# A change to a kernel

A Trainium2 kernel in Tile. Each change is traced through the code before it is run; then its result is given, and at the end why.

## The inputs

From the reference program:

~~~python
kernel_name = 'mk_adj_resnorm_d4_adj_256_214e18'
~~~

The reference program's inputs, by name, type and shape:

~~~text
x: float32 [4096, 256]
adj: int32 [4096, 4096]
L0_gnn_W: float32 [256, 256]
L0_gnn_a_src: float32 [4, 64]
L0_gnn_a_dst: float32 [4, 64]
L1_gnn_W: float32 [4, 256, 64]
L1_gnn_a: float32 [4, 128, 1]
L2_gnn_W1: float32 [256, 256]
L2_gnn_b1: float32 [256]
L2_gnn_W2: float32 [256, 256]
L2_gnn_b2: float32 [256]
L2_gnn_W3: float32 [256, 256]
L2_gnn_b3: float32 [256]
L2_gnn_a: float32 [2, 256]
L3_gnn_W: float32 [256, 256]
L3_gnn_a: float32 [512, 1]
L3_gnn_fc_W: float32 [512, 256]
~~~

## The kernel

This version passes the check below. Lines that stand in the diff are not repeated here, as marked.

~~~python
# ... lines 1 to 12 stand in the diff
PSUM = bass.MemoryType.PSUM
DRAM = bass.MemoryType.DRAM
P = 128
N = 4096
# ... lines 17 to 51 stand in the diff
        return ap.rearrange("(t p) f -> p t f", p=P)
    def load_vec(col, vec):
        with nc.allow_non_contiguous_dma(reason="a short vector onto the partitions"):
            nc.sync.dma_start(out=col, in_=vec.rearrange("(p o) -> p o", o=1))
    def score_weights(wext, c0, nat, ablk, ncol):
        w = work.tile([P, KT, F], F32, name="work")
        nc.sync.dma_start(out=w, in_=to_tiles(nat))
        for m in range(KT):
            pw = psum_misc()
            for k in range(KT):
                nc.tensor.matmul(pw[:, :ncol], w[:, k, m * P:(m + 1) * P], ablk[:, k, :],
# ... lines 63 to 78 stand in the diff
    def weights1():
        a = ins["a1"]
        return weights_heads4(ins["W1T"], ins["W1"], lambda h: a[h, :64], lambda h: a[h, 64:])
    def weights2():
        H = 2
        wext = wpool.tile([P, KT, F + 8], F32, name="wext")
        nc.sync.dma_start(out=wext[:, :, :F], in_=to_tiles(ins["W23T"]))
        brow = small.tile([1, F + 2 * H], F32, name="brow")
        nc.sync.dma_start(out=brow[:, :F], in_=ins["b23"].rearrange("(o f) -> o f", o=1))
        for n, (w, b) in enumerate((("W21", "b21"), ("W22", "b22"))):
            ablk = small.tile([P, KT, H], F32, name=f"ablk2_{n}")
            nc.vector.memset(ablk, 0.0)
            for h in range(H):
                load_vec(ablk[:, h, h:h + 1], ins["a2"][h, n * P:(n + 1) * P])
            score_weights(wext, F + n * H, ins[w], ablk, H)
            bcol = small.tile([P, KT], F32, name=f"bcol_{n}")
            for k in range(KT):
                load_vec(bcol[:, k:k + 1], ins[b][k * P:(k + 1) * P])
            pb = psum_misc()
            for k in range(KT):
                nc.tensor.matmul(pb[:1, :H], bcol[:, k:k + 1], ablk[:, k, :],
                                 start=(k == 0), stop=(k == KT - 1))
# ... lines 101 to 349 stand in the diff
    import concourse.tile as _tile
    from concourse import mybir as _mybir
    from concourse.bass_utils import run_bass_kernel_spmd as _run
# ... lines 353 to 359 stand in the diff
        "a0d": a["L0_gnn_a_dst"],
        "W1": a["L1_gnn_W"].transpose(0, 2, 1).reshape(F, F),
        "W1T": a["L1_gnn_W"].transpose(1, 0, 2).reshape(F, F),
        "a1": a["L1_gnn_a"].reshape(4, 128),
        "W21": a["L2_gnn_W1"],
        "b21": a["L2_gnn_b1"],
        "W22": a["L2_gnn_W2"],
        "b22": a["L2_gnn_b2"],
        "W23T": a["L2_gnn_W3"].T,
        "b23": a["L2_gnn_b3"],
        "a2": a["L2_gnn_a"],
        "W3T": a["L3_gnn_W"].T,
        "a3": a["L3_gnn_a"].reshape(2 * F),
        "fc3": a["L3_gnn_fc_W"],
    }
    nc = _bacc.Bacc("TRN2", target_bir_lowering=False, num_devices=1)
    arrays, ins = {}, {}
    for name, v in laid.items():
        v = _np.ascontiguousarray(v)
        arrays[f"in_{name}_dram"] = v
        ins[name] = nc.dram_tensor(f"in_{name}_dram", v.shape, _mybir.dt.from_np(v.dtype),
                                   kind="ExternalInput").ap()
    out = nc.dram_tensor("out_0_dram", (N, F), F32, kind="ExternalOutput").ap()
    with _tile.TileContext(nc) as tc:
        kernel_body(tc, ins, out)
    r = _run(nc, [arrays], core_ids=[0])
    return r.results[0]["out_0_dram"]
~~~

## The check

Each version is built for the chip and then run in the instruction-level simulator with its race detector on. The run must end, and the outputs must be finite and agree with the reference within bounds. A version can fail by a data race, a semaphore race, a deadlock, NaN or inf, wrong values, a read of memory that it has not written, or a refusal by the build. The simulator fills memory that was never written with NaN and refuses most reads of bytes that still belong to an earlier tile. Tile gives a tile its slot at its first write; tiles of one tag take their slots in the order in which the code first writes them, while other ready work may be reordered; a deadlock over slots is found when the kernel is built.

## Change 1, to the kernel above

~~~diff
--- before.py
+++ after.py
@@ -1,12 +1,15 @@
 from contextlib import ExitStack
 import concourse.bass as bass
 import concourse.tile as tile
-from concourse import bass_isa, mybir
+from concourse import mybir
 from concourse.masks import make_identity
 from concourse._compat import with_exitstack
 F32 = mybir.dt.float32
+BF16 = mybir.dt.bfloat16
+FP8 = mybir.dt.float8e4
 I32 = mybir.dt.int32
 I8 = mybir.dt.int8
+U8 = mybir.dt.uint8
 AF = mybir.ActivationFunctionType
 ALU = mybir.AluOpType
 AX = mybir.AxisListType
@@ -17,35 +20,47 @@
 F = 256
 NT = N // P
 KT = F // P
+BT = 4
+W = BT * P
+NB = NT // BT
+JG = 8
 NEG_SLOPE = 0.2
 SLOPE = 1.0 - NEG_SLOPE
 EPS = 1e-5
 BANK = 512
-FLOOR = 32.0
-BLK = 8 * P
+SHIFT = 40.0
+ONE = 56.0
+H4, D4 = 4, 64
+C4 = D4 + 1
+VW = 2 * C4 * 3
 @with_exitstack
 def kernel_body(ctx: ExitStack, tc: tile.TileContext, ins: dict, out: bass.AP):
     nc = tc.nc
     const = ctx.enter_context(tc.tile_pool(name="const", bufs=1))
-    wpool = ctx.enter_context(tc.tile_pool(name="w", bufs=1))
+    wpool = ctx.enter_context(tc.tile_pool(name="w", bufs=2))
+    once = ctx.enter_context(tc.tile_pool(name="once", bufs=1))
+    srows = ctx.enter_context(tc.tile_pool(name="srows", bufs=5))
     small = ctx.enter_context(tc.tile_pool(name="small", bufs=1))
-    work = ctx.enter_context(tc.tile_pool(name="work", bufs=4))
+    node = ctx.enter_context(tc.tile_pool(name="node", bufs=2))
+    vpool = ctx.enter_context(tc.tile_pool(name="v", bufs=1))
+    mkpool = ctx.enter_context(tc.tile_pool(name="mk", bufs=6))
+    work = ctx.enter_context(tc.tile_pool(name="work", bufs=3))
+    mpool = ctx.enter_context(tc.tile_pool(name="m", bufs=3))
     xio = ctx.enter_context(tc.tile_pool(name="xio", bufs=2))
-    mpool = ctx.enter_context(tc.tile_pool(name="m", bufs=1))
-    ypool = ctx.enter_context(tc.tile_pool(name="y", bufs=1))
     dram = ctx.enter_context(tc.tile_pool(name="xs", bufs=1, space=DRAM))
-    pacc = ctx.enter_context(tc.tile_pool(name="pacc", bufs=4, space=PSUM))
-    prow = ctx.enter_context(tc.tile_pool(name="prow", bufs=1, space=PSUM))
+    pacc = ctx.enter_context(tc.tile_pool(name="pacc", bufs=6, space=PSUM))
     pmisc = ctx.enter_context(tc.tile_pool(name="pmisc", bufs=2, space=PSUM))
     ident = const.tile([P, P], F32, name="ident")
     make_identity(nc, ident)
     ones = const.tile([1, P], F32, name="ones")
     nc.vector.memset(ones, 1.0)
-    mask = const.tile([P, NT, N], I8, name="mask")
-    def load_adj(raw, j, i0):
-        cols = slice(i0, i0 + raw.shape[1])
-        nc.sync.dma_start(out=raw, in_=ins["adjT"][j * P:(j + 1) * P, cols])
-        nc.vector.tensor_scalar(mask[:, j, cols], raw, 0.0, None, op0=ALU.not_equal)
+    mhalf = const.tile([P, BT], F32, name="mhalf")
+    nc.vector.memset(mhalf, -0.5)
+    maskD = dram.tile([NB, P, NT, W], U8, name="maskD")
+    xD = [None] + [dram.tile([N, F], F32, name=f"x{n}") for n in (1, 2, 3)]
+    sD = [dram.tile([NB, 16, P], F32, name=f"s{n}") for n in range(4)]
+    vD = [None, dram.tile([H4, P, NT, VW], BF16, name="v1"),
+          dram.tile([2, P, 16, 258], F32, name="v2"), dram.tile([4, P, 16, F + 1], F32, name="v3")]
     def psum_misc():
         return pmisc.tile([P, BANK], F32, name="pm")
     def to_tiles(ap):
@@ -63,16 +78,15 @@
                                  start=(k == 0), stop=(k == KT - 1))
             nc.vector.tensor_copy(wext[:, m, c0:c0 + ncol], pw[:, :ncol])
     def weights_heads4(wT, nat, src, dst):
-        H, D = 4, 64
         wext = wpool.tile([P, KT, F + 8], F32, name="wext")
         nc.sync.dma_start(out=wext[:, :, :F], in_=to_tiles(wT))
-        ablk = small.tile([P, KT, 2 * H], F32, name="ablk")
+        ablk = small.tile([P, KT, 2 * H4], F32, name="ablk")
         nc.vector.memset(ablk, 0.0)
-        for h in range(H):
-            r = slice((h % 2) * D, (h % 2) * D + D)
+        for h in range(H4):
+            r = slice((h % 2) * D4, (h % 2) * D4 + D4)
             load_vec(ablk[r, h // 2, h:h + 1], src(h))
-            load_vec(ablk[r, h // 2, H + h:H + h + 1], dst(h))
-        score_weights(wext, F, nat, ablk, 2 * H)
+            load_vec(ablk[r, h // 2, H4 + h:H4 + h + 1], dst(h))
+        score_weights(wext, F, nat, ablk, 2 * H4)
         return wext, None
     def weights0():
         return weights_heads4(ins["W0T"], ins["W0"], lambda h: ins["a0s"][h], lambda h: ins["a0d"][h])
@@ -101,249 +115,300 @@
             nc.vector.tensor_copy(brow[:, F + n * H:F + (n + 1) * H], pb[:1, :H])
         return wext, brow
     def weights3():
-        wext = wpool.tile([P, KT, F + 8], F32, name="wext")
+        wext = once.tile([P, KT, 2 * F + 2], F32, name="wext3")
+        fc = to_tiles(ins["fc3"])
+        for n in range(2):
+            nc.sync.dma_start(out=wext[:, :, 2 + n * F:2 + (n + 1) * F], in_=fc[:, n * KT:(n + 1) * KT, :])
         ablk = small.tile([P, KT, 2], F32, name="ablk3")
         for n in range(2):
             for k in range(KT):
                 load_vec(ablk[:, k, n:n + 1], ins["a3"][(n * KT + k) * P:(n * KT + k + 1) * P])
         score_weights(wext, 0, ins["W3T"], ablk, 2)
-        nc.vector.tensor_copy(wext[:, :, F + 0:F + 3:2], wext[:, :, 0:2])
-        nc.vector.tensor_scalar(wext[:, :, F + 1:F + 4:2], wext[:, :, 0:2], -1.0, None, op0=ALU.mult)
         return wext, None
-    def project(x_src, wext, brow, H, last):
-        V = 2 if last else H
-        D = F if last else F // H
-        w = D + 1
-        vals = const.tile([P, NT, 4 * 65], F32, name="vals")
-        heads = 1 if last else H
-        vh = vals[:, :, :heads * w].rearrange("p t (h w) -> p t h w", w=w)
-        nc.vector.memset(vh[:, :, :, D], 1.0)
-        sd = small.tile([P, NT, 2 * V], F32, name="sd")
-        lo = F if last else 0
-        n = F + 2 * V - lo
-        for t in range(NT):
-            rows_t = x_src[t * P:(t + 1) * P, :]
-            if last:
-                xt = vals[:, t, :F]
+    class Nodes:
+        def __init__(self, n, weights):
+            self.n = n
+            self.H = (4, 4, 2, 1)[n]
+            self.wext, self.brow = weights
+            H = self.H
+            self.d = node.tile([P, NT, 4], F32, name="d")
+            self.e = node.tile([P, NT, 4], F32, name="e")
+            self.g = node.tile([P, NT, 4], F32, name="g")
+            if n == 0:
+                self.home()
+        def home(self):
+            n = self.n
+            if n < 2:
+                self.v = [vpool.tile([P, NT, VW], BF16, name=f"v{h}") for h in range(H4)]
+            elif n == 2:
+                self.v = [vpool.tile([P, 16, 258], F32, name=f"v{t}") for t in range(2)]
             else:
-                xt = xio.tile([P, F], F32, name="xt")
-            nc.sync.dma_start(out=xt, in_=rows_t)
-            pt = psum_misc()
-            for k in range(KT):
-                nc.tensor.transpose(pt[:, k * P:(k + 1) * P], xt[:, k * P:(k + 1) * P], ident)
-            xT = xio.tile([P, 4, P], F32, name="xT")
-            nc.vector.tensor_copy(xT[:, :KT, :], pt[:, :F].rearrange("p (k i) -> p k i", k=KT))
-            pp = psum_misc()
-            for k in range(KT):
-                nc.tensor.matmul(pp[:, :n], xT[:, k, :], wext[:, k, lo:F + 2 * V],
-                                 start=(k == 0), stop=(k == KT - 1 and brow is None))
-            if brow is not None:
-                nc.tensor.matmul(pp[:, :n], ones, brow, start=False, stop=True)
-            if not last:
-                nc.scalar.copy(vh[:, t, :, :D], pp[:, :F].rearrange("p (h d) -> p h d", h=H))
-            nc.vector.tensor_copy(sd[:, t, :], pp[:, n - 2 * V:n])
-        return vals, sd, V, D
-    def node_terms(sd, V, last):
-        ext = small.tile([P, 2, V], F32, name="ext")
-        by_head = sd[:, :, V:].rearrange("p t v -> p v t")
-        nc.vector.tensor_reduce(ext[:, 0, :], by_head, AX.X, ALU.max)
-        nc.vector.tensor_reduce(ext[:, 1, :], by_head, AX.X, ALU.min)
-        nc.vector.tensor_scalar(ext[:, 1, :], ext[:, 1, :], -1.0, None, op0=ALU.mult)
-        top = small.tile([P, 2, V], F32, name="top")
-        nc.gpsimd.partition_all_reduce(top, ext, P, bass_isa.ReduceOp.max)
-        dd = small.tile([P, NT, V], F32, name="dd")
-        up = small.tile([P, NT, V], F32, name="up")
-        base = small.tile([P, NT, V], F32, name="base")
-        low = small.tile([P, NT, V], F32, name="low")
-        edge = small.tile([P, NT, V], F32, name="edge")
-        for v in range(V):
-            s, d = sd[:, :, v], sd[:, :, V + v]
-            dmax, minus_dmin = top[:, 0, v:v + 1], top[:, 1, v:v + 1]
-            nc.vector.tensor_scalar(dd[:, :, v], d, dmax, None, op0=ALU.subtract)
-            nc.vector.tensor_scalar(up[:, :, v], d, minus_dmin, None, op0=ALU.add)
-            nc.vector.tensor_scalar(base[:, :, v], s, dmax, SLOPE, op0=ALU.add, op1=ALU.mult)
-            nc.vector.tensor_scalar(low[:, :, v], s, minus_dmin, SLOPE, op0=ALU.subtract, op1=ALU.mult)
-            neg = last and v == 1
-            nc.vector.tensor_scalar(edge[:, :, v], dd[:, :, v], NEG_SLOPE, 0.0 if neg else -FLOOR,
-                                    op0=ALU.mult, op1=ALU.add)
-        nc.scalar.activation(edge, edge, AF.Exp)
-        return dd, up, base, low, edge
-    class Row:
-        def __init__(self, blk, NI, v, terms, neg):
-            self.blk, self.NI, self.v, self.terms, self.neg = blk, NI, v, terms, neg
-            self.j = 0
-        def neighbours(self, upto):
-            cols = slice(self.blk * self.NI * P, (self.blk + 1) * self.NI * P)
-            up = self.terms[1]
-            if self.j == 0:
-                self.m = mpool.tile([P, BLK], F32, name="m")
-            m = self.m[:, :self.NI * P]
-            while self.j < upto:
-                j, self.j = self.j, self.j + 1
-                upj = up[:, j, self.v:self.v + 1]
-                if j == 0:
-                    nc.vector.tensor_scalar(m, mask[:, j, cols], upj, None, op0=ALU.mult)
+                self.v = [vpool.tile([P, 16, F + 1], F32, name=f"v{t}") for t in (2, 3, 0, 1)]
+            if n == 0:
+                return
+            last = NT - BT
+            for t, v in enumerate(self.v):
+                if n == 1:
+                    nc.sync.dma_start(out=v[:, :last, :], in_=vD[1][t, :, :last, :])
                 else:
-                    nc.vector.scalar_tensor_tensor(m, mask[:, j, cols], upj, m, op0=ALU.mult, op1=ALU.max)
-        def finish(self):
-            tiles = slice(self.blk * self.NI, (self.blk + 1) * self.NI)
-            base, low = (x[:, tiles, self.v] for x in self.terms[2:4])
-            c = xio.tile([P, 8], F32, name="c")
-            for it in range(0, self.NI, 4):
+                    k = 16 if t % 2 == 0 else 12
+                    nc.sync.dma_start(out=v[:, :k, :], in_=vD[n][t, :, :k, :])
+        def project(self, x, blk):
+            n, H = self.n, self.H
+            stay = n == 0 or blk == NB - 1
+            sblk = xio.tile([P, 4, BT], F32, name="sblk")
+            for it in range(BT):
+                j = blk * BT + it
                 pt = psum_misc()
-                for q in range(4):
-                    nc.tensor.transpose(pt[:, q * P:(q + 1) * P],
-                                        self.m[:, (it + q) * P:(it + q + 1) * P], ident)
-                nc.vector.tensor_reduce(c[:, it:it + 4], pt.rearrange("p (q j) -> p q j", q=4),
-                                        AX.X, ALU.max)
-            c = c[:, :self.NI]
-            rho = xio.tile([P, 8], F32, name="rho")[:, :self.NI]
-            nc.vector.scalar_tensor_tensor(rho, c, SLOPE, low, op0=ALU.mult, op1=ALU.add)
-            if self.neg:
-                nc.vector.tensor_scalar(rho, rho, 0.0, None, op0=ALU.min)
+                for k in range(KT):
+                    nc.tensor.transpose(pt[:, k * P:(k + 1) * P], x[:, it, k * P:(k + 1) * P], ident)
+                xT = xio.tile([P, KT, P], F32, name="xT")
+                nc.scalar.copy(xT, pt[:, :F].rearrange("p (k i) -> p k i", k=KT))
+                def product(c0, c1):
+                    pp = psum_misc()
+                    for k in range(KT):
+                        nc.tensor.matmul(pp[:, :c1 - c0], xT[:, k, :], self.wext[:, k, c0:c1],
+                                         start=(k == 0), stop=(k == KT - 1 and self.brow is None))
+                    if self.brow is not None:
+                        nc.tensor.matmul(pp[:, :c1 - c0], ones, self.brow, start=False, stop=True)
+                    return pp
+                if n < 2:
+                    pp = product(0, F + 2 * H)
+                    self.terms(pp[:, F:F + H], pp[:, F + H:F + 2 * H], sblk, j, it)
+                    self.split(pp, j, stay)
+                elif n == 2:
+                    pp = product(0, F + 2 * H)
+                    self.terms(pp[:, F:F + H], pp[:, F + H:F + 2 * H], sblk, j, it)
+                    t, jt = divmod(j, 16)
+                    dst = self.v[t][:, jt, :] if stay else xio.tile([P, 258], F32, name="st")
+                    d2 = dst.rearrange("p (h c) -> p h c", h=2)
+                    nc.scalar.copy(d2[:, :, :P], pp[:, :F].rearrange("p (h c) -> p h c", h=2))
+                    nc.gpsimd.memset(d2[:, :, P:], 1.0)
+                    if not stay:
+                        nc.sync.dma_start(out=vD[2][t, :, jt, :], in_=dst)
+                else:
+                    t, jt = divmod(j, 16)
+                    for sign in range(2):
+                        pp = product(0 if sign == 0 else 2 + F, 2 + F if sign == 0 else 2 + 2 * F)
+                        c0 = 2 if sign == 0 else 0
+                        if sign == 0:
+                            self.terms(pp[:, 0:1], pp[:, 1:2], sblk, j, it)
+                        tt = 2 * sign + t
+                        dst = self.v[tt][:, jt, :] if stay else xio.tile([P, F + 1], F32, name="st")
+                        nc.scalar.copy(dst[:, :F], pp[:, c0:c0 + F])
+                        nc.gpsimd.memset(dst[:, F:], 1.0)
+                        if not stay:
+                            nc.sync.dma_start(out=vD[3][tt, :, jt, :], in_=dst)
+            tiles = slice(blk * BT, (blk + 1) * BT)
+            if n < 2:
+                nc.scalar.activation(self.g[:, tiles, :], sblk.rearrange("p h t -> p t h"), AF.Exp, scale=-SLOPE)
+            elif n == 2:
+                nc.scalar.activation(self.e[:, tiles, :H], self.d[:, tiles, :H], AF.Exp, scale=NEG_SLOPE,
+                                     bias=self.cshift(NEG_SLOPE))
             else:
-                nc.vector.tensor_scalar(rho, rho, FLOOR, None, op0=ALU.max)
-            self.r = xio.tile([P, 8], F32, name="r")
-            nc.vector.tensor_sub(self.r[:, :self.NI], base, rho)
-        def on_every_partition(self):
-            pr = prow.tile([P, BLK], F32, name="pr")
-            for it in range(self.NI):
-                nc.tensor.transpose(pr[:, it * P:(it + 1) * P],
-                                    self.r[:, it:it + 1].to_broadcast([P, P]), ident)
-            return pr
-    def attend(row, following, vals, c0, w, each_j):
-        blk, NI, v, neg = row.blk, row.NI, row.v, row.neg
-        dd, _, _, _, edge = row.terms
-        W = NI * P
-        pr = row.on_every_partition()
-        values_stationary = w <= P
-        per = min(BANK // w, 4)
-        banks = [pacc.tile([P, BANK], F32, name="acc") for _ in range(-(-NI // per))]
-        for j in range(NT):
-            each_j(j)
-            p = work.tile([P, BLK], F32, name="work")
-            nc.scalar.activation(p[:, :W], pr[:, :W], AF.Exp, bias=dd[:, j, v:v + 1])
-            nc.vector.scalar_tensor_tensor(p[:, :W], p[:, :W], edge[:, j, v:v + 1],
-                                           mask[:, j, blk * W:(blk + 1) * W],
-                                           op0=ALU.min if neg else ALU.max, op1=ALU.min)
-            v_j = vals[:, j, c0:c0 + w]
-            if values_stationary:
-                for n, bank in enumerate(banks):
-                    nc.tensor.matmul(bank[:w, :], v_j, p[:, n * BANK:(n + 1) * BANK],
-                                     start=(j == 0), stop=(j == NT - 1))
+                nc.scalar.activation(self.e[:, tiles, 0], self.d[:, tiles, 0], AF.Exp, scale=NEG_SLOPE,
+                                     bias=self.cshift(NEG_SLOPE))
+                nc.scalar.activation(self.e[:, tiles, 1], self.d[:, tiles, 1], AF.Exp, scale=NEG_SLOPE,
+                                     bias=self.cshift(-NEG_SLOPE))
+            rows = H * BT
+            ps = psum_misc()
+            nc.tensor.transpose(ps[:rows, :P], sblk[:, :H, :].rearrange("p h t -> p (h t)"), ident)
+            srow = xio.tile([16, P], F32, name="srow")
+            nc.vector.tensor_copy(srow[:rows, :], ps[:rows, :P])
+            nc.sync.dma_start(out=sD[n][blk, :rows, :], in_=srow[:rows, :])
+        def cshift(self, slope):
+            key = f"c{'p' if slope > 0 else 'n'}"
+            if not hasattr(tc, "_gat_" + key):
+                c = const.tile([P, 1], F32, name=key)
+                nc.vector.memset(c, -SHIFT * SLOPE if slope > 0 else SHIFT * SLOPE)
+                setattr(tc, "_gat_" + key, c)
+            return getattr(tc, "_gat_" + key)
+        def terms(self, s, d, sblk, j, it):
+            n, H = self.n, self.H
+            if n < 2:
+                nc.vector.tensor_copy(sblk[:, :, it], s)
+                nc.vector.tensor_copy(self.d[:, j, :], d)
+                nc.vector.tensor_scalar(self.e[:, j, :], d, -1.0, None, op0=ALU.mult)
+                return
+            nc.vector.tensor_scalar(sblk[:, :H, it], s, SLOPE, None, op0=ALU.mult)
+            nc.vector.tensor_scalar(self.d[:, j, :H], d, -SHIFT, None, op0=ALU.add)
+            if n == 3:
+                nc.vector.tensor_scalar(self.d[:, j, 1:2], d, -1.0, SHIFT, op0=ALU.mult, op1=ALU.add)
+        def split(self, pp, j, stay):
+            V = xio.tile([P, H4, 2, C4], F32, name="V")
+            for u, slope in enumerate((1.0, NEG_SLOPE)):
+                nc.scalar.activation(V[:, :, u, D4], pp[:, F + H4:F + 2 * H4], AF.Exp, scale=slope)
+            nc.vector.tensor_tensor(V[:, :, :, :D4],
+                                    pp[:, :F].rearrange("p (h o c) -> p h o c", h=H4, o=1).to_broadcast([P, H4, 2, D4]),
+                                    V[:, :, :, D4:].to_broadcast([P, H4, 2, D4]), op=ALU.mult)
+            Vh = V.rearrange("p h u c -> p h (u c)")
+            parts = xio.tile([P, H4, 3, 2 * C4], BF16, name="parts")
+            nc.scalar.copy(parts[:, :, 0, :], Vh)
+            nc.gpsimd.tensor_tensor(Vh, Vh, parts[:, :, 0, :], op=ALU.subtract)
+            nc.vector.tensor_copy(parts[:, :, 1, :], Vh)
+            nc.gpsimd.tensor_tensor(parts[:, :, 2, :], Vh, parts[:, :, 1, :], op=ALU.subtract)
+            if stay:
+                for h in range(H4):
+                    nc.scalar.copy(self.v[h][:, j, :].rearrange("p (c a) -> p a c", a=3), parts[:, h, :, :])
             else:
-                for it in range(NI):
-                    k = it % per
-                    nc.tensor.matmul(banks[it // per][:, k * w:(k + 1) * w],
-                                     p[:, it * P:(it + 1) * P], v_j,
-                                     start=(j == 0 and k == 0), stop=(j == NT - 1),
-                                     skip_group_check=True)
-            if following is not None:
-                following.neighbours(min(NT, (j + 1) * NT // (NT - 4)))
-                if j == NT - 2:
-                    following.finish()
-        if values_stationary:
-            for n, bank in enumerate(banks):
-                at = xio.tile([w, BANK], F32, name="xT")
-                nc.scalar.copy(at, bank[:w, :])
-                banks[n] = psum_misc()
-                for k in range(per):
-                    nc.tensor.transpose(banks[n][:, k * w:(k + 1) * w], at[:, k * P:(k + 1) * P],
-                                        ident[:w, :w])
-        slots = [banks[it // per][:, (it % per) * w:(it % per + 1) * w] for it in range(NI)]
-        rec = xio.tile([P, 8], F32, name="rec")
-        for n, bank in enumerate(banks):
-            k = min(per, NI - n * per)
-            sums = bank[:, :k * w].rearrange("p (s w) -> p s w", w=w)[:, :, w - 1]
-            nc.vector.reciprocal(rec[:, n * per:n * per + k], sums)
-        return slots, rec
-    def all_rows(NI, V, terms, last):
-        rows = [Row(blk, NI, v, terms, last and v == 1) for blk in range(NT // NI) for v in range(V)]
-        rows[0].neighbours(NT)
-        rows[0].finish()
+                st = xio.tile([P, H4, VW], BF16, name="st")
+                nc.scalar.copy(st.rearrange("p h (c a) -> p h a c", a=3), parts)
+                nc.sync.dma_start(out=vD[self.n][:, :, j, :].rearrange("h p c -> p h c"), in_=st)
+    def masks(n, blk):
+        tiles = []
+        for g in range(NT // JG):
+            mk = mkpool.tile([P, JG, W], U8, name="mk")
+            js = slice(g * JG, (g + 1) * JG)
+            if n == 0:
+                for q in range(0, JG, 2):
+                    raw = work.tile([P, 2, W], I32, name="work")
+                    nc.sync.dma_start(out=raw, in_=ins["adjB"][blk, :, g * JG + q:g * JG + q + 2, :])
+                    nc.gpsimd.tensor_scalar(mk[:, q:q + 2, :], raw, ONE, 0.0, op0=ALU.mult, op1=ALU.add)
+                nc.sync.dma_start(out=maskD[blk, :, js, :], in_=mk)
+            else:
+                nc.sync.dma_start(out=mk, in_=maskD[blk, :, js, :])
+            tiles.append(mk)
+        return tiles
+    def words(ap):
+        return ap.rearrange("p j i -> p (j i)").bitcast(I32)
+    def rows_everywhere(n, blk, H):
+        rows = []
+        for h in range(H):
+            sb = srows.tile([P, W], F32, name="sb")
+            src = sD[n][blk, h * BT:(h + 1) * BT, :].rearrange("k p -> (k p)")
+            nc.sync.dma_start(out=sb, in_=src.partition_broadcast(P))
+            rows.append(sb)
         return rows
-    def norm_store(y, blk, NI, dst):
-        mv = xio.tile([P, 8, 2], F32, name="mv")
-        for it in range(NI):
-            st = xio.tile([P, 6], F32, name="st")
+    def load_rows(n, blk):
+        y = xio.tile([P, BT, F], F32, name="y")
+        src = ins["x"] if n == 0 else xD[n]
+        nc.sync.dma_start(out=y, in_=to_tiles(src[blk * W:(blk + 1) * W, :]))
+        return y
+    def norm(y):
+        mv = xio.tile([P, BT, 2], F32, name="mv")
+        for it in range(BT):
+            st = xio.tile([P, 6], F32, name="bst")
             nc.vector.bn_stats(st, y[:, it, :])
             nc.vector.bn_aggr(mv[:, it, :], st)
-        rstd = xio.tile([P, 8], F32, name="rstd")
-        nc.vector.tensor_scalar(rstd[:, :NI], mv[:, :NI, 1], EPS, None, op0=ALU.add)
-        nc.scalar.activation(rstd[:, :NI], rstd[:, :NI], AF.Sqrt)
-        nc.vector.reciprocal(rstd[:, :NI], rstd[:, :NI])
-        for it in range(NI):
+        rstd = xio.tile([P, BT], F32, name="rstd")
+        nc.vector.tensor_scalar(rstd, mv[:, :, 1], EPS, None, op0=ALU.add)
+        nc.gpsimd.tensor_tensor(rstd, rstd, mhalf, op=ALU.pow)
+        for it in range(BT):
             nc.vector.tensor_scalar(y[:, it, :], y[:, it, :], mv[:, it, 0:1], rstd[:, it:it + 1],
                                     op0=ALU.subtract, op1=ALU.mult)
-        nc.sync.dma_start(out=to_tiles(dst[blk * NI * P:(blk + 1) * NI * P, :]), in_=y)
-    def layer(x_src, x_dst, H, weights, each_j=lambda blk, v, j: None):
-        NI = 8
-        wext, brow = weights
-        vals, sd, V, D = project(x_src, wext, brow, H, False)
-        rows = all_rows(NI, H, node_terms(sd, V, False), False)
-        for n, row in enumerate(rows):
-            blk, h = row.blk, row.v
-            if h == 0:
-                y = ypool.tile([P, NI, F], F32, name="y")
-                nc.sync.dma_start(out=y, in_=to_tiles(x_src[blk * NI * P:(blk + 1) * NI * P, :]))
-            following = rows[n + 1] if n + 1 < len(rows) else None
-            slots, rec = attend(row, following, vals, h * (D + 1), D + 1, lambda j: each_j(blk, h, j))
-            for it in range(NI):
-                yh = y[:, it, h * D:(h + 1) * D]
-                nc.vector.scalar_tensor_tensor(yh, slots[it][:, :D], rec[:, it:it + 1], yh,
-                                               op0=ALU.mult, op1=ALU.add)
-            if h == H - 1:
-                norm_store(y, blk, NI, x_dst)
-    def last_layer(x_src, x_dst, weights, fcw):
-        NI = 4
-        wext, brow = weights
-        vals, sd, V, D = project(x_src, wext, brow, 1, True)
-        rows = all_rows(NI, V, node_terms(sd, V, True), True)
-        for n, row in enumerate(rows):
-            blk, v = row.blk, row.v
-            if v == 0:
-                hb = ypool.tile([P, 2, NI, F], F32, name="y")
-            following = rows[n + 1] if n + 1 < len(rows) else None
-            slots, rec = attend(row, following, vals, 0, F + 1, lambda j: None)
-            for it in range(NI):
-                nc.vector.tensor_scalar(hb[:, v, it, :], slots[it][:, :F], rec[:, it:it + 1],
-                                        -1.0 if v else 1.0, op0=ALU.mult, op1=ALU.mult)
-            if v == 0:
-                continue
-            for it in range(NI):
-                pt = psum_misc()
-                for q in range(2 * KT):
-                    sign, k = divmod(q, KT)
-                    nc.tensor.transpose(pt[:, q * P:(q + 1) * P],
-                                        hb[:, sign, it, k * P:(k + 1) * P], ident)
-                hT = xio.tile([P, 4, P], F32, name="xT")
-                nc.scalar.copy(hT, pt.rearrange("p (q i) -> p q i", q=4))
-                pz = psum_misc()
-                for q in range(4):
-                    nc.tensor.matmul(pz[:, :F], hT[:, q, :], fcw[:, q, :], start=(q == 0), stop=(q == 3))
-                e = xio.tile([P, F], F32, name="xt")
-                nc.vector.tensor_scalar(e, pz[:, :F], 0.0, None, op0=ALU.min)
-                nc.scalar.activation(e, e, AF.Exp)
-                y = hb[:, 0, it, :]
-                nc.vector.scalar_tensor_tensor(y, pz[:, :F], 0.0, vals[:, blk * NI + it, :F],
-                                               op0=ALU.max, op1=ALU.add)
-                nc.vector.scalar_tensor_tensor(y, e, -1.0, y, op0=ALU.add, op1=ALU.add)
-            norm_store(hb[:, 0], blk, NI, x_dst)
-    x1, x2, x3 = (dram.tile([N, F], F32, name=f"x{n}") for n in (1, 2, 3))
-    with tc.tile_pool(name="stage", bufs=2) as stage:
-        w0 = weights0()
+    def attend_bits(nodes, blk, h, mk, sb, y):
+        accs = [pacc.tile([P, BANK], F32, name="acc") for _ in range(BT)]
+        v = nodes.v[h]
+        for j0 in range(0, NT, 2):
+            sg = work.tile([P, 2, W], I8, name="sg")
+            for q in range(2):
+                j = j0 + q
+                if j % 4 == 3:
+                    nc.vector.tensor_scalar(sg[:, q, :], sb[h], nodes.e[:, j, h:h + 1], -1.0,
+                                            op0=ALU.is_lt, op1=ALU.mult)
+                else:
+                    nc.scalar.activation(sg[:, q, :], sb[h], AF.Sign, bias=nodes.d[:, j, h:h + 1])
+            g, jq = divmod(j0, JG)
+            mw = words(mk[g][:, jq:jq + 2, :])
+            m = mpool.tile([P, 2, 2, W], U8, name="mm")
+            nc.vector.tensor_tensor(words(m[:, 1]), words(sg), mw, op=ALU.bitwise_and)
+            nc.vector.tensor_tensor(words(m[:, 0]), words(m[:, 1]), mw, op=ALU.bitwise_xor)
+            m8 = m.bitcast(FP8)
+            for q in range(2):
+                j = j0 + q
+                for it in range(BT):
+                    for u in range(2):
+                        nc.tensor.matmul(accs[it][:, u * 195:(u + 1) * 195], m8[:, u, q, it * P:(it + 1) * P],
+                                         v[:, j, u * 195:(u + 1) * 195],
+                                         start=(j == 0 and u == 0), stop=(j == NT - 1),
+                                         skip_group_check=True)
+        r = xio.tile([P, BT, 2, C4], F32, name="r")
+        t = xio.tile([P, BT, C4], F32, name="t")
+        for it in range(BT):
+            nc.vector.tensor_reduce(r[:, it].rearrange("p u c -> p (u c)"),
+                                    accs[it][:, :VW].rearrange("p (c a) -> p c a", a=3), AX.X, ALU.add)
+            nc.vector.scalar_tensor_tensor(t[:, it, :], r[:, it, 1, :], nodes.g[:, blk * BT + it, h:h + 1],
+                                           r[:, it, 0, :], op0=ALU.mult, op1=ALU.add)
+        rec = xio.tile([P, BT], F32, name="rec")
+        nc.vector.reciprocal(rec, t[:, :, D4])
+        for it in range(BT):
+            yh = y[:, it, h * D4:(h + 1) * D4]
+            nc.vector.scalar_tensor_tensor(yh, t[:, it, :D4], rec[:, it:it + 1], yh, op0=ALU.mult, op1=ALU.add)
+    def attend_weights(nodes, blk, v, mk, sb):
+        n = nodes.n
+        w, per, h = (129, 3, v) if n == 2 else (257, 1, 0)
+        neg = n == 3 and v == 1
+        accs = [pacc.tile([P, BANK], F32, name="acc") for _ in range(-(-BT // per))]
         for j in range(NT):
-            load_adj(work.tile([P, BLK], I32, name="work"), j, 0)
-        def next_block(blk, h, j):
-            if h < 2 and blk < 3:
-                load_adj(stage.tile([P, 4 * P], I32, name="raw"), j, (8 * (blk + 1) + 4 * h) * P)
-        layer(ins["x"], x1, 4, w0, next_block)
-    layer(x1, x2, 4, weights1())
-    layer(x2, x3, 2, weights2())
-    with tc.tile_pool(name="fc", bufs=1) as fcp:
-        fcw = fcp.tile([P, 4, F], F32, name="fcw")
-        nc.sync.dma_start(out=fcw, in_=to_tiles(ins["fc3"]))
-        last_layer(x3, out, weights3(), fcw)
+            if j % 2 == 0:
+                pair = work.tile([P, 2, W], F32, name="work")
+            p = pair[:, j % 2, :]
+            nc.scalar.activation(p, sb[h], AF.Exp, bias=nodes.d[:, j, v:v + 1], scale=-1.0 if neg else 1.0)
+            g, jq = divmod(j, JG)
+            nc.vector.scalar_tensor_tensor(p, p, nodes.e[:, j, v:v + 1], mk[g][:, jq, :],
+                                           op0=ALU.min if neg else ALU.max, op1=ALU.mult)
+            t, jt = divmod(j, 16)
+            vj = nodes.v[t][:, jt, v * w:(v + 1) * w] if n == 2 else nodes.v[2 * v + t][:, jt, :]
+            for it in range(BT):
+                k = it % per
+                nc.tensor.matmul(accs[it // per][:, k * w:(k + 1) * w], p[:, it * P:(it + 1) * P], vj,
+                                 start=(j == 0 and k == 0), stop=(j == NT - 1), skip_group_check=True)
+        slots = [accs[it // per][:, (it % per) * w:(it % per + 1) * w] for it in range(BT)]
+        rec = xio.tile([P, BT], F32, name="rec")
+        for b, acc in enumerate(accs):
+            k = min(per, BT - b * per)
+            nc.vector.reciprocal(rec[:, b * per:b * per + k],
+                                 acc[:, :k * w].rearrange("p (s w) -> p s w", w=w)[:, :, w - 1])
+        return slots, rec
+    def layer(nodes, following):
+        n = nodes.n
+        nxt = following() if following is not None else None
+        for blk in range(NB):
+            mk = masks(n, blk)
+            sb = rows_everywhere(n, blk, nodes.H)
+            y = load_rows(n, blk)
+            if n < 2:
+                for h in range(H4):
+                    attend_bits(nodes, blk, h, mk, sb, y)
+            elif n == 2:
+                for h in range(2):
+                    slots, rec = attend_weights(nodes, blk, h, mk, sb)
+                    for it in range(BT):
+                        yh = y[:, it, h * P:(h + 1) * P]
+                        nc.vector.scalar_tensor_tensor(yh, slots[it][:, :P], rec[:, it:it + 1], yh,
+                                                       op0=ALU.mult, op1=ALU.add)
+            else:
+                hp = once.tile([P, BT, F], F32, name="hp")
+                slots, rec = attend_weights(nodes, blk, 0, mk, sb)
+                for it in range(BT):
+                    nc.vector.tensor_scalar(hp[:, it, :], slots[it][:, :F], rec[:, it:it + 1], None, op0=ALU.mult)
+                slots, rec = attend_weights(nodes, blk, 1, mk, sb)
+                nc.vector.tensor_scalar(rec, rec, -1.0, None, op0=ALU.mult)
+                for it in range(BT):
+                    z = hp[:, it, :]
+                    nc.vector.scalar_tensor_tensor(z, slots[it][:, :F], rec[:, it:it + 1], z,
+                                                   op0=ALU.mult, op1=ALU.add)
+                    e = once.tile([P, F], F32, name="el")
+                    nc.vector.tensor_scalar(e, z, 0.0, None, op0=ALU.min)
+                    nc.scalar.activation(e, e, AF.Exp)
+                    yt = y[:, it, :]
+                    nc.vector.scalar_tensor_tensor(yt, z, 0.0, yt, op0=ALU.max, op1=ALU.add)
+                    nc.vector.scalar_tensor_tensor(yt, e, -1.0, yt, op0=ALU.add, op1=ALU.add)
+            norm(y)
+            dst = out if n == 3 else xD[n + 1]
+            nc.sync.dma_start(out=to_tiles(dst[blk * W:(blk + 1) * W, :]), in_=y)
+            if nxt is not None:
+                if blk == NB - 1:
+                    nxt.home()
+                nxt.project(y, blk)
+        return nxt
+    nodes = Nodes(0, weights0())
+    for blk in range(NB):
+        nodes.project(load_rows(0, blk), blk)
+    nodes = layer(nodes, lambda: Nodes(1, weights1()))
+    nodes = layer(nodes, lambda: Nodes(2, weights2()))
+    nodes = layer(nodes, lambda: Nodes(3, weights3()))
+    layer(nodes, None)
 def kernel(**inputs):
     import numpy as _np
     import concourse.bacc as _bacc
@@ -353,7 +418,7 @@
     a = {name: _np.asarray(v) for name, v in inputs.items()}
     laid = {
         "x": a["x"],
-        "adjT": a["adj"].T,
+        "adjB": a["adj"].reshape(NB, W, NT, P).transpose(0, 3, 2, 1),
         "W0": a["L0_gnn_W"],
         "W0T": a["L0_gnn_W"].T,
         "a0s": a["L0_gnn_a_src"],
~~~

### Trace

1. The diff, in order.
 - Imports and constants: BF16, FP8 and U8 are added. Blocks become BT=4 tiles (W=512, NB=8), mask groups JG=8, C4=65, VW=390.
 - Pools: the resident mask goes. New pools are `once`, `srows`(5), `node`(2), `v`(1) and `mk`(6); `pacc` has 6 banks and `pmisc` 2. DRAM tiles `maskD`, `sD`, `vD` are added.
 - Weights: `weights3` now holds 2 score columns plus two halves of `fc3`.
 - `Nodes`: `home`, `project`, `terms`, `split`, `cshift` replace project/node_terms/Row.
 - `masks`, `rows_everywhere`, `norm`, `attend_bits`, `attend_weights`, `layer`: the new main loop.
 - Host: `adjT` becomes `adjB`.

2. SBUF space per partition, padded to 32 bytes.
 - const: 512+512+32+32+32=1120. w: 2112×2=4224. once: 4128+4096+1024=9248. srows: 2048×5=10240. small: about 1280.
 - node: 3×512×2=3072. v: four tags at 32×390×2=24960, giving 99840. mk: 4096×6=24576.
 - work: tag `work` 4096×3 plus tag `sg` 1024×3 =15360. m: 2048×3=6144.
 - xio: sblk 64, xT 1024, st 3136, srow 512, V 2080, parts 3136, y 4096, mv/bst/rstd/rec 128, r 2080, t 1056 =17312, twice 34624.
 - Total: 209728 bytes. The Trainium skill's SBUF page gives about 208 KiB usable, so about 3,100 bytes remain. PSUM is 6+2=8 banks, exactly all.

3. Host layout. `reshape(NB, W, NT, P).transpose(0, 3, 2, 1)` gives element [blk,p,t,w] = adj[blk*512+w, t*128+p]: sources on partitions, targets along the free dim. `masks` reads tiles g*8+q and the next into `raw`, then writes 56*adj as U8 to `mk[:, q:q+2]`. Q=0,2,4,6 fill all 8 slices before `maskD` is stored. Later layers read `maskD`, which layer 0 has fully stored.

4. Do the bits make correct weights? 56 is 0x38, sign 0, exponent 7, mantissa 0: 1.0 in fp8e4. `AF.Sign` gives -1, 0 or 1 as I8: 0xFF, 0x00 or 0x01. AND with 0x38 gives 0x38 only for 0xFF. At j%4==3, `is_lt` against `nodes.e` = -d, times -1, gives 0xFF for s<-d, the same test. XOR puts the remaining neighbours in `m[:, 0]`. The I32 view has 2*512/4=256 words on all three operands. The Trainium skill's page on DVE scalar operands says bitwise ops act on raw bits exactly on the lane.

5. The arithmetic of layers 0 and 1. Slice u=0 holds exp(d) and u=1 holds exp(0.2d). Dividing exp(lrelu(s+d)) by exp(s) leaves exp(d) or exp(0.2d)·exp(-0.8s); `g` is exp(-0.8s), and t = r1*g + r0. This matches. `split` forms hi, mid and lo BF16 parts; 130 columns by 3 parts is 390, `(c a)` puts the parts innermost, and `tensor_reduce` over a=3 adds them back in F32. Its product reads one PSUM operand and one SBUF operand.

6. PSUM groups in `attend_bits`. At j=0,u=0 `start` clears the bank; u=1 writes columns 195..389 without start, finds clear bits and overwrites. At j=1..31 both halves add. Could the second start hit another group? Each `it` has its own bank. Four banks per head from six: head 1's third bank waits for head 0's first, whose readers come earlier in code. It closes. The stationary operand is fp8 and the moving one bf16; neither is fp32. The Trainium skill does not say whether the two may be mixed; the array processes one element per cell either way, so a small risk stays.

7. `attend_weights`, n=2. w=129, per=3: `it` 0..2 take columns 0..386 of bank 0, `it` 3 columns 0..128 of bank 1; start falls on k=0, first in each. Column 128 is the memset 1.0, and `w - 1` reads it. For n=3 each `it` has 257 columns in its own bank; two calls share the six slots in order.

8. Shifts. n=2 and n=3: p=exp(0.8s+d-40), e=exp(0.2(d-40)-32)=exp(0.2d-40); the max is lrelu divided by exp(0.2s). Negative head: p=exp(-0.8s-d+40), e=exp(-0.2d+8+32); the min is right. e^40 is 2.4e17, times 56 and 4096 still finite. `cshift` writes each constant before the activation that reads it.

9. `weights3`: `to_tiles(fc3)` has four tiles; halves go to columns 2..257 and 258..513, and `score_weights` writes columns 0 and 1. `product(0, 258)` yields s, d and half 0; `product(258, 514)` half 1. Applying fc before attention is linear, and `rec` times -1 supplies the former sign. The residual is `y` from `xD[3]`, as before.

10. Is any value tile read before it is written?
 - Layer 0: project covers j=0..31 with `stay`.
 - n=1: `home` loads slices 0..27 from blocks 0..6, block 7 writes 28..31.
 - n=2: `v[0]` loads 16, `v[1]` 12; block 7 gives divmod(28,16)=(1,12), filling 12..15.
 - n=3: k alternates 16,12,16,12, and block 7 writes `v[1]` and `v[3]`, slots 12..15.
 Unused heads of `d`, `sblk` and `g` are not read: `:H` bounds the n=2 reads, and `sD` stores `:rows`.

11. `sD` rows: transpose gives h*4+t on partitions, rows = 16, 8, 4. `rows_everywhere` takes rows h*4..h*4+3 flattened, 512 values in target order. Matched.

12. Slot cycles? `mk`: block 1 takes two free slots, the third waits for block 0's first, read only by earlier attends. Those need `sg`, `mm`, `acc`, not `work`, so raw loads queued ahead cannot block them. `srows`: 4 live of 5. `home` comes after all attends of the last block, so old `v0`..`v3` can be released; n=3 asks in order v2, v3, v0, v1, and layer 2 holds only v0 and v1. `wext` and `node` with 2 slots hold current and next; the third use replaces a layer already finished. `y` with 2 slots is freed by `project` and the store. No cycle.

13. Remaining operands. GpSimd touches only `raw`, `mk`, `V`, `parts`, `st`/value tiles and `rstd`: all SBUF. `pow` with -0.5 gives the inverse root of var+eps. Matmul widths 195, 257, 258, 260 and 256 fit a bank. Orders between engines and through DRAM tiles come from tracked tile accesses.

14. Weighing. No fault follows from the lines. The riskiest new access is the `home` reload joined with the last block's projection; `last = NT - BT` and `k = 16 if t % 2 == 0 else 12` close it. The tight SBUF total closes with about 3,100 bytes left, and the fp8-by-bf16 matmul is the leftover doubt. The forecast is a pass.

Verdict before the run: it passes the check (chance of passing: 83 in 100).

### Result

The version passed the check. It also gave the right result on a Trainium2 chip.

## Why change 1 passed

A near version read memory that it had not written, or went out of bounds:

~~~text
RuntimeError: Attempt to read data for sbuf tensor v0_14414 (id: 1657) accessed memory that's potentially conflicting with
  - v0_14303 (line 142, id: 1639)
~~~

From that version to this one:

~~~diff
--- before.py
+++ after.py
@@ -363,6 +363,4 @@
     def layer(nodes, following):
         n = nodes.n
-        if n > 0:
-            nodes.home()
         nxt = following() if following is not None else None
         for blk in range(NB):
~~~

The easiest place to break is the handover of the value tiles. In the last block `layer` runs `nxt.home()` and then `nxt.project(y, blk)`. For layer 1, `home` makes fresh tiles and loads only `v[:, :last, :]`, slices 0 to 27. Slices 28 to 31 come from `project`, whose `stay = n == 0 or blk == NB - 1` puts them straight into `self.v` and never into `vD`. So `home` must run once, before that projection, and the tiles it makes must be the ones that layer 1 reads. The printed version keeps this: its only call for n > 0 is under `if blk == NB - 1:`.

The near version also called `nodes.home()` at the start of `layer` for n > 0. That replaced `self.v` with new tiles of the same tags, reloaded slices 0 to 27 and left 28 to 31 unwritten. With one slot per tag, those bytes still belonged to the earlier `v0`. The message says this: a read of `v0_14414` meets memory of `v0_14303`. Likely these are the second and first `v0` of layer 1. Layers 2 and 3 would lack slots 12 to 15 of the odd-numbered entries of `self.v` in the same way (not run).

The deciding rule, that a read must not touch bytes still owned by an earlier tile, comes from the check and the message; the missing writes come from the code.

The trace in hindsight. Step 10 decided it: it counted 28 loaded slices plus 28 to 31 from block 7 for layer 1, and 12 plus 4 for the later layers. Step 12 added that `home` follows the last block's attends.

Step 13 is false in "GpSimd touches only `raw`, `mk`, `V`, `parts`, `st`/value tiles and `rstd`": the `pow` line also reads `mhalf`, an SBUF tile. Its list "195, 257, 258, 260 and 256" omits 264, from `product(0, F + 2 * H)` at H=4, and 129, from layer 2's attention; both fit a bank of 512.

Step 12 is false in "read only by earlier attends": in layer 0 the store `nc.sync.dma_start(out=maskD[blk, :, js, :], in_=mk)` reads each `mk` tile too. That store also comes earlier in the code, so the slot is still released. Step 8's "the max is lrelu divided by exp(0.2s)" leaves out an exponential and a constant: the max is exp(lrelu(s+d)) divided by exp(0.2s), times exp(-40), and both factors cancel in the division by the sum.

The space total recounts to 209728 bytes, leaving about 3,100. The result settles the doubt about the fp8-by-bf16 matmul: it passed the simulator and gave the right result on the chip.

To carry over. When a reused tile is filled partly by a reload and partly by a later direct write, check that the allocating call runs exactly once before both, and that the reader uses that same tile.
